# A change to a kernel

A Trainium2 kernel in raw Bass. Each change is traced through the code before it is run; then its result is given, and at the end why.

## The inputs

From the reference program:

~~~python
kernel_name = 'mk_gps_d1_gnn_r8_b9fd58'
~~~

The reference program's inputs, by name, type and shape:

~~~text
x: float32 [1250, 512]
src: int32 [20000]
dst: int32 [20000]
edge_attr_8: float32 [20000, 8]
L0_gnn_Wq: float32 [512, 512]
L0_gnn_bq: float32 [512]
L0_gnn_Wk: float32 [512, 512]
L0_gnn_bk: float32 [512]
L0_gnn_Wv: float32 [512, 512]
L0_gnn_bv: float32 [512]
L0_gnn_Wo: float32 [512, 512]
L0_gnn_bo: float32 [512]
L0_mix_w_qkv: float32 [1536, 512]
L0_mix_w_out: float32 [512, 512]
L0_mix_gamma: float32 [512]
L0_ffn_Wg: float32 [512, 8]
L0_ffn_W1: float32 [8, 512, 1024]
L0_ffn_b1: float32 [8, 1024]
L0_ffn_W2: float32 [8, 1024, 512]
L0_ffn_b2: float32 [8, 512]
~~~

## The kernel

This version passes the check below. Parts that the changes do not touch are left out, as marked.

~~~python
import numpy as np
import concourse.bass as bass
from concourse import mybir
from contextlib import ExitStack
F32, BF16, I32 = mybir.dt.float32, mybir.dt.bfloat16, mybir.dt.int32
F32R = mybir.dt.float32r
ALU, ACT, AX = mybir.AluOpType, mybir.ActivationFunctionType, mybir.AxisListType
P = 128
N, D = 1250, 512
HEADS, DK = 8, 64
E = 20000
NT = (N + P - 1) // P
NPAD = NT * P
LAST = N - (NT - 1) * P
KC = D // P
EPS = 1e-5
EP = 125
ET = E // EP
EG = 4
GROUPS = ET // EG
# ... lines 21 to 26 stand in the diff
ROWS = N + E // S
RT = (ROWS + P - 1) // P
MG = (RT + 3) // 4
REC = 2 + HEADS
BIG = 1e30
NOBODY = 1e6
NONODE = 4096.0
YW = DK + 1
NE, HID = 8, 1024
HC = HID // P
TOPK = 2
XT = (TOPK * N + NE * (P - 1) + NE) // P
# ... lines 39 to 41 left out
class Steps:
    def __init__(self, eng, sem):
        self.eng, self.sem, self.done, self.base, self.k = eng, sem, 0, None, 0
    def link(self, ins):
        ins.then_inc(self.sem, 1)
        self.k += 1
        self.eng.wait_ge(self.sem, self.k + (self.done if self.base is None else self.base))
# ... lines 49 to 56 left out
def gps_layer(nc, x, src, dst, edge_attr, Wq, bq, Wk, bk, Wv, bv, Wo, bo, w_qkv, w_out, gamma,
              Wg, W1, b1, W2, b2, out):
    ctx = ExitStack()
    with ctx:
        base = ((nc.sbuf_base + 63) // 64) * 64
        def at(name, kb, shape, dt=F32):
            return place(name, shape, dt, base + int(kb * KB))
# ... lines 64 to 67 left out
        def sem(name):
            return ctx.enter_context(nc.semaphore(name))
# ... lines 70 to 85 left out
        bias_q = at("bias_q", 6, [P, D])
        bias_k = at("bias_k", 8, [P, D])
        bias_v = at("bias_v", 10, [P, D])
# ... lines 89 to 94 left out
        before = at("before", 97, [P, 2, EG, P], BF16)
# ... lines 96 to 104 left out
        onehot_loT = at("onehot_loT", 128, [P, ET, P], BF16)
        onehot_hi = at("onehot_hi", 168, [P, ET, NT], BF16)
# ... lines 107 to 109 left out
        first_b = at("first_b", 191.5, [P, ET, 2, NT], BF16)
# ... lines 111 to 114 left out
        parts = at("parts", 174, [P, ET, 2])
# ... lines 116 to 128 left out
        XNT = at("XNT", 36, [P, KC, NPAD])
        Wqkv = at("Wqkv", 56, [P, 3, KC, D])
        send = [at(f"send{j}", 80 + 2 * j, [P, D]) for j in range(2)]
        xn = [at(f"xn{j}", 84 + 2 * j, [P, D]) for j in range(2)]
        XNs = at("XNs", 88, [P, KC, P])
        raw = at("raw", 56, [P, 12, D])
# ... lines 135 to 156 left out
        table = at("table", 6, [P, RT, S, REC])
        YR = at("YR", 44, [P, RT, HEADS, YW])
# ... lines 159 to 161 left out
        logit = at("logit", 145.125, [P, KVB, S, HEADS])
        prob = at("prob", 145.625, [P, KVB, S, HEADS])
        rowmax = at("rowmax", 143.5625, [P, RT, HEADS])
        rowfloor = at("rowfloor", 146.125, [P, HEADS])
# ... lines 166 to 173 stand in the diff
        Y = at("Y", 176, [P, NT + 1, HEADS, YW])
        yden = at("yden", 202, [P, NT, HEADS])
# ... lines 176 to 179 left out
        hn = at("hn", 72, [P, NT, D])
# ... lines 181 to 190 left out
        pos_i = at("pos_i", 193.75, [P, TOPK, NT], I32)
# ... lines 192 to 202 left out
        W1_s = at("W1_s", 124, [P, 2, 2, KC * HID], F32R)
        W2_s = at("W2_s", 60, [P, 2, 2, HC * D], F32R)
# ... lines 205 to 209 left out
        back = at("back", 36, [P, 4, D])
        psum = ctx.enter_context(nc.psum_tensor("psum", [P, 8, 512], F32))
        bank = [psum[:, i, :] for i in range(8)]
        def bf(b):
            return bank[b][:, 0:256].bitcast(BF16)
        sent_h = nc.dram_tensor("tokens_by_expert", [XT * P, D], F32, kind="Internal").ap()
        got_y = nc.dram_tensor("expert_rows", [XT * P, D], F32, kind="Internal").ap()
        q_dram = nc.dram_tensor("q_rows", [NPAD, D], F32, kind="Internal").ap()
        x_dram = nc.dram_tensor("residual", [NPAD, D], F32, kind="Internal").ap()
        kv_dram = nc.dram_tensor("kv_rows", [NPAD, 2 * D], F32, kind="Internal").ap()
        table_d = nc.dram_tensor("sorted_edges", [RT * P * S, REC], F32, kind="Internal").ap()
        names = """consts edges_in pad_ready x_in empty_ready empty_out onehot_lo_ready loT_psum loT_ready
            same_psum before_ready counts_psum counts_ready first_ready rowcount_ready prefix_psum
            found_psum places_ready staged dve gp xn_ready tr_psum tr_done unit_psum send_ready
# ... lines 224 to 234 stand in the diff
        gath = [sem(f"gathered{j}") for j in range(KVB)]
        sent = [sem(f"sent{j}") for j in range(2)]
        hrow_in = [sem(f"hrow_in{j}") for j in range(2)]
        y_out = [sem(f"y_out{j}") for j in range(2)]
# ... lines 239 to 245 stand in the diff
            assert GROUPS == TURN * NT
            for g in range(TURN):
                step(g, 0, g, max(0, 2 - g), 0)
            with eng.Fori(1, NT - 1) as n:
# ... lines 250 to 256 left out
        def _(sp):
# ... lines 258 to 261 left out
            sp.dma_start(src_i[0:EP, :], src.rearrange("(p t) -> p t", t=ET)).then_inc(q.edges_in, 16)
            sp.dma_start(dst_i[0:EP, :], dst.rearrange("(p t) -> p t", t=ET)).then_inc(q.edges_in, 16)
            sp.dma_start(att[0:EP, :], edge_attr.rearrange("(p t) h -> p (t h)", t=ET)).then_inc(q.edges_in, 16)
            for i, w in enumerate((Wq, Wk, Wv)):
                sp.dma_start(Wqkv[:, i, :, :], w.rearrange("(k p) d -> p k d", p=P)).then_inc(wts["wqkv"], 16)
            def row(to, b, arrived):
                sp.dma_start(to[:, :], b.rearrange("(a d) -> a d", a=1).broadcast_to([P, D])).then_inc(arrived, 16)
            for t, b in ((bias_q, bq), (bias_k, bk), (bias_v, bv), (bias_o, bo)):
                row(t, b, wts["bias"])
            sp.wait_ge(q.empty_ready, 1)
            sp.dma_start(table_d.rearrange("(p r) c -> p (r c)", p=P), empty[:, :, :]).then_inc(q.empty_out, 16)
            sp.wait_ge(q.zero_ready, 1)
# ... lines 274 to 286 stand in the diff
                sp.wait_ge(scat[j], 16 * (ET // 2))
            sp.dma_start(table[:, :, :, :], table_d.rearrange("(t p s) c -> p t (s c)", p=P, s=S)
                         .rearrange("p t (s c) -> p t s c", s=S)).then_inc(wts["table"], 16)
            for i in range(NT):
                sp.wait_ge(q.x_done, i + 1)
# ... lines 292 to 295 left out
            sp.dma_start(Wo_s[:, :, :], Wo.rearrange("(k p) d -> p k d", p=P)).then_inc(wts["wo"], 16)
            def load_up(e):
                sp.dma_start(W1_s[:, (e + 1) % 2, 1, :].bitcast(F32).rearrange("p (k h) -> p k h", k=KC),
                             W1[e, :, :].rearrange("(k p) h -> p k h", p=P)).then_inc(w1_in[e % 2], 16)
            def load_down(e):
                sp.dma_start(W2_s[:, (e + 1) % 2, 1, :].bitcast(F32).rearrange("p (k d) -> p k d", k=HC),
                             W2[e, :, :].rearrange("(k p) d -> p k d", p=P)).then_inc(w2_in[e % 2], 16)
# ... lines 303 to 310 left out
            sp.dma_start(Wg_s[:, :, :], Wg.rearrange("(k p) e -> p k e", p=P)).then_inc(wts["wg"], 16)
            sp.wait_ge(q.owners_ready, 1)
            for e in range(2):
                load_bias(b2_s, b2, e, b2_in)
            sp.wait_ge(q.tokens_sent, 16 * NT * TOPK)
            load_down(1)
            for e in range(2, NE):
                last = sp.value_load(tile_end_i[0:1, e - 2:e - 1], min_val=1, max_val=XT)
                sp.wait_ge(q.hid_psum, last)
                load_up(e)
                sp.wait_ge(q.hid_biased, last)
                load_bias(b1_s, b1, e, b1_in)
                sp.wait_ge(q.ye_psum, last)
                load_down(e)
                sp.wait_ge(q.ye_ready, last + 2)
                load_bias(b2_s, b2, e, b2_in)
            for i in range(NT):
                sp.wait_ge(q.combined, TOPK * (i + 1))
# ... lines 329 to 331 left out
        def _(gp):
# ... lines 333 to 361 left out
            gp.memset(empty[:, :, 2:REC], -BIG).then_inc(q.empty_ready, 1)
            gp.wait_ge(q.places_ready, 1)
            gp.wait_ge(q.empty_out, 16)
            def scatter(n, b, left):
# ... lines 366 to 369 left out
                gp.tensor_copy(stage_r[b][:, :, :], records[:, bass.ds(n * SG, SG), :]).then_inc(q.staged, 1)
                gp.wait_ge(q.staged, n + 1)
                apart(gp)
                for j in range(SG):
                    gp.indirect_dma_start(table_d, bass.IndirectOffsetOnAxis(ap=stage_i[b][0:EP, j:j + 1], axis=0),
                                          stage_r[b][0:EP, j, :], None,
                                          bounds_check=RT * P * S - 1, oob_is_err=False).then_inc(scat[b], 16)
# ... lines 377 to 385 left out
                gp.wait_ge(q.kv_zero, b + 1)
# ... lines 387 to 394 stand in the diff
                gp.wait_ge(q.idx_ready, t + 1)
                apart(gp)
                gp.indirect_dma_start(QG[b][:, :], None, q_dram,
                                      bass.IndirectOffsetOnAxis(ap=idx[b][:, S:S + 1], axis=0),
                                      bounds_check=N - 1, oob_is_err=False).then_inc(gath[b], 16)
                for s in range(S):
                    gp.indirect_dma_start(KV[b][:, s, :], None, kv_dram,
                                          bass.IndirectOffsetOnAxis(ap=idx[b][:, s:s + 1], axis=0),
                                          bounds_check=N - 1, oob_is_err=False).then_inc(gath[b], 16)
# ... lines 404 to 408 left out
            with gp.Fori(0, (RT - KVB) // KVB) as n:
# ... lines 410 to 412 left out
                    gather(n * KVB + u + KVB, u)
# ... lines 414 to 450 stand in the diff
                    gp.wait_ge(q.combined, m - 3)
                gp.indirect_dma_start(back[:, m % 4, :], None, got_y, bass.IndirectOffsetOnAxis(ap=pos_i[:, k, i:i + 1], axis=0),
                                      bounds_check=XT * P - 1, oob_is_err=False).then_inc(back_in[m % 4], 16)
        @block.scalar
        def _(act):
            act.wait_ge(q.consts, 1)
            act.wait_ge(q.var_ready, 1)
            act.activation(rstd[:, :], mv[:, :, 1], ACT.Sqrt, bias=eps_c[:, :]).then_inc(q.std_ready, 1)
            def transposed(g, to):
                act.wait_ge(q.tr_psum, g + 1)
                act.copy(to, bank[g % 2][:, :].rearrange("p (a b) -> p a b", a=KC)).then_inc(q.tr_done, 1)
            for i in range(NT):
                transposed(i, XNT[:, :, i * P:(i + 1) * P])
            act.wait_ge(q.tr_done, NT)
            act.copy(XNs[:, :, :], XNT[:, :, 0:P]).then_inc(q.xs_ready, 1)
            def sort_act(g, n, u, first, last):
                if not last:
                    act.wait_ge(q.loT_psum, g + 1)
# ... lines 469 to 475 stand in the diff
                    act.wait_ge(q.counts_psum, g - 1)
                    apart(act)
                    bk = bank[4 + u % 2]
                    act.copy(count[:, bass.ds((g - 2) * EG, EG), :], bk[:, 0:EG * NT].rearrange("p (a b) -> p a b", a=EG))
                    act.copy(within[:, bass.ds((g - 2) * EG, EG), :],
# ... lines 481 to 488 stand in the diff
            for g in range(12):
                transposed(NT + 4 + g, mixT[:, :, g * P:(g + 1) * P])
            for i in range(NT):
                act.wait_ge(q.q_sub, i + 1)
                act.activation(qs[i % 2][:, :], qs[i % 2][:, :], ACT.Exp).then_inc(q.q_exp, 1)
                if i >= 1:
                    act.wait_ge(q.qt_psum, i)
                    act.copy(QT[:, :, (i - 1) * P:i * P], bank[(i - 1) % 2][:, :].rearrange("p (a b) -> p a b", a=KC)).then_inc(q.qt_done, 1)
            act.wait_ge(q.qt_psum, NT)
            act.copy(QT[:, :, (NT - 1) * P:NPAD], bank[(NT - 1) % 2][:, :].rearrange("p (a b) -> p a b", a=KC)).then_inc(q.qt_done, 1)
# ... lines 499 to 503 left out
            for i in range(NT):
                act.wait_ge(q.ke_psum, i + 1)
                act.copy(KE[0:rows_of(i), i, :], bank[i % 2][0:rows_of(i), :]).then_inc(q.ke_done, 1)
            for i in range(NT):
                act.wait_ge(q.mixvar_ready, i + 1)
                act.activation(rstd[:, i:i + 1], mv[:, i, 1:2], ACT.Sqrt, bias=eps_c[:, :]).then_inc(q.mixstd_ready, 1)
            act.wait_ge(q.x_done, NT)
# ... lines 511 to 520 left out
            def copy_rows(t, b):
                act.wait_ge(q.y_psum, t + 1)
                apart(act)
                act.copy(YR[:, bass.ds(t, 1), :, 0:DK],
                         bank[b][:, :].rearrange("p (a h d) -> p a h d", a=1, h=HEADS)).then_inc(q.y_copied, 1)
            exp_rows(0, 0)
            with act.Fori(0, RT // KVB) as n:
# ... lines 528 to 530 left out
            copy_rows(RT - 1, (RT - 1) % KVB)
            for g in range(MG):
# ... lines 533 to 538 stand in the diff
                act.wait_ge(q.yt_psum, i + 1)
                act.copy(YT[:, :, i * P:(i + 1) * P], bank[i % 2][:, :].rearrange("p (a b) -> p a b", a=KC)).then_inc(q.yt_done, 1)
            act.wait_ge(q.var_ready, 2)
            act.activation(rstd[:, :], mv[:, :, 1], ACT.Sqrt, bias=eps_c[:, :]).then_inc(q.std_ready, 1)
            for i in range(NT):
                act.wait_ge(q.ht_psum, i + 1)
                act.copy(HT[:, :, i * P:(i + 1) * P], bank[i % 2][:, :].rearrange("p (a b) -> p a b", a=KC)).then_inc(q.ht_done, 1)
# ... lines 546 to 555 left out
            def tokens_high(i, b, more=True):
# ... lines 557 to 560 left out
                act.copy(hTt[:, b, 0, :, :], bank[0][:, :].rearrange("p (a b) -> p a b", a=KC)).then_inc(q.th_high, 1)
            def hidden(i, b):
# ... lines 563 to 565 left out
                act.copy(hidT[:, 0, :, :], psum[:, 3:5, :].rearrange("p a (c n) -> p (a c) n", c=4)).then_inc(q.hidT_high, 1)
            act.wait_ge(q.tokens_sent, 16 * NT * TOPK)
# ... lines 568 to 584 left out
        def _(pe):
# ... lines 586 to 596 left out
            pe.wait_ge(wts["wqkv"], 48)
            def sort_pe(g, n, u, first, last):
                if not last:
                    pe.wait_ge(q.onehot_lo_ready, g + 1)
                    for c in range(EG):
                        mm = nc.tensor.transpose(bf(u % 2)[:, c * P:(c + 1) * P], onehot_lo[:, u, c, :], identb[:, :])
                    mm.then_inc(q.loT_psum, 1)
# ... lines 604 to 612 stand in the diff
                    if not isinstance(g, int) or g >= 4:
                        pe.wait_ge(q.counts_ready, g - 3)
# ... lines 615 to 655 stand in the diff
                if u >= 2:
                    pe.wait_ge(q.lin_done, u - 1)
                for c in range(KC):
                    mm = nc.tensor.matmul(bank[2 + u % 2][:, :], XNT[:, c, i * P:(i + 1) * P], w_of(c), start=c == 0, stop=c == KC - 1)
# ... lines 660 to 709 left out
            pe.wait_ge(q.x_done, NT)
# ... lines 711 to 723 left out
            pe.wait_ge(q.nodes_ready, 1)
            pe.wait_ge(q.y_copied, RT + KVB)
# ... lines 726 to 732 stand in the diff
                for t in ts:
                    mm = nc.tensor.transpose(bank[2 + g % 2][0:HEADS, (t % 4) * P:(t % 4 + 1) * P], nodes8[:, t, :], ident[:, :])
                mm.then_inc(q.lt_psum, 1)
            pe.wait_ge(q.m_scan, 1)
# ... lines 737 to 755 stand in the diff
                if i >= 2:
                    pe.wait_ge(q.yt_done, i - 1)
# ... lines 758 to 760 left out
            pe.wait_ge(wts["wo"], 16)
# ... lines 762 to 768 left out
            for i in range(NT):
                pe.wait_ge(q.h_ready, i + 1)
                if i >= 2:
                    pe.wait_ge(q.ht_done, i - 1)
                for c in range(KC):
                    mm = nc.tensor.transpose(bank[i % 2][:, c * P:(c + 1) * P], hn[:, i, c * P:(c + 1) * P], ident[:, :])
                mm.then_inc(q.ht_psum, 1)
            pe.wait_ge(wts["wg"], 16)
            pe.wait_ge(q.wo_done, NT)
            pe.wait_ge(q.ht_done, NT)
# ... lines 779 to 782 left out
            pe.wait_ge(q.both_ready, 1)
            nc.tensor.matmul(bank[3][:, 0:NT * NE], low_f[:, :], both[:, :, :].rearrange("p t e -> p (t e)"), start=True, stop=True)
            nc.tensor.matmul(bank[4][:, 0:NT * NE], ones_f[:, :], both[:, :, :].rearrange("p t e -> p (t e)"), start=True, stop=True).then_inc(q.ranks_psum, 1)
            pe.wait_ge(q.owners_ready, 1)
# ... lines 787 to 842 left out
        def _(dve):
# ... lines 844 to 854 left out
            for i in range(NT):
                if i >= 2:
                    dve.wait_ge(q.tr_psum, i - 1)
                V_.tensor_scalar(xn[i % 2][:, :], X[:, i, :], mv[:, i, 0:1], rstd[:, i:i + 1], ALU.subtract, ALU.mult).then_inc(q.xn_ready, 1)
# ... lines 859 to 864 left out
            v.link(V_.tensor_tensor(onehot_hi[:, :, :], iota10[:, :].unsqueeze(1).broadcast_to([P, ET, NT]),
                                    hi_b[:, :].unsqueeze(2).broadcast_to([P, ET, NT]), ALU.is_equal))
            V_.tensor_copy(records[:, :, 0], dst_i[:, :])
# ... lines 868 to 877 stand in the diff
                        dve.wait_ge(q.counts_psum, g - 3)
                    V_.tensor_tensor(onehot_lo[:, u, :, :], iotab[:, :].unsqueeze(1).broadcast_to([P, EG, P]),
                                     lo_b[:, bass.ds(g * EG, EG)].unsqueeze(2).broadcast_to([P, EG, P]), ALU.is_equal).then_inc(q.onehot_lo_ready, 1)
                if not first:
                    dve.wait_ge(q.same_psum, g - 1)
                    if not isinstance(g, int) or g >= 4:
# ... lines 884 to 890 stand in the diff
            dve.wait_ge(q.counts_ready, ET // EG)
# ... lines 892 to 895 left out
            v.link(V_.tensor_scalar(deg[:, :], upto[:, ET - 1, :], float(S - 1), None, ALU.add))
            v.link(V_.tensor_copy(deg_i[:, :], deg[:, :]))
# ... lines 898 to 903 stand in the diff
            v.link(V_.tensor_copy(tot[:, :], bank[3][:, NT:2 * NT]))
            v.link(V_.tensor_tensor_scan(blk0[:, :], tot[:, :], zeros_r[:, 0:NT], 0.0, ALU.add, ALU.add))
            v.link(V_.tensor_tensor(blk0[:, :], blk0[:, :], tot[:, :], ALU.subtract))
            v.link(V_.tensor_tensor(start4[:, :], rows_in[:, :], blk0[:, :], ALU.add))
# ... lines 908 to 918 stand in the diff
                v.enter(n, 4)
                for b in range(2):
                    g = n * 2 + b
                    dve.wait_ge(q.found_psum, g + 1)
                    v.link(V_.tensor_tensor(found[:, :, :, :], bank[6 + b][:, 0:LG * 2 * NT].rearrange("p (a b c) -> p a b c", a=LG, b=2),
                                            onehot_hi[:, bass.ds(g * LG, LG), :].unsqueeze(2).broadcast_to([P, LG, 2, NT]), ALU.mult))
                    v.link(V_.tensor_reduce(parts[:, bass.ds(g * LG, LG), :], found[:, :, :, :], AX.X, ALU.add))
                    dve.nop().then_inc(q.parts_ready, 1)
            v.leave(ET // LG // 2)
            dve.wait_ge(q.parts_ready, ET // LG)
            v.link(V_.scalar_tensor_tensor(place_f[:, :], parts[:, :, 0], 256.0, parts[:, :, 1], ALU.mult, ALU.add))
            v.link(V_.tensor_tensor(place_f[:, :], place_f[:, :], ranks[:, :], ALU.add))
# ... lines 931 to 936 stand in the diff
            v.link(V_.tensor_scalar(block_f[:, :], block_f[:, :], -1.0, None, ALU.add))
            v.link(V_.tensor_scalar(nodebase[:, :], block_f[:, :], float(P), None, ALU.mult))
            v.link(V_.tensor_copy(block_i[:, :], block_f[:, :]))
            def q_finish(i):
# ... lines 941 to 945 left out
                V_.tensor_tensor(t, t, qrec[:, :].unsqueeze(2).broadcast_to([P, HEADS, DK]), ALU.mult).then_inc(q.q_ready, 1)
# ... lines 947 to 977 left out
            for c in range(KC):
                dve.wait_ge(q.m_psum, c + 1)
                V_.tensor_scalar(Mx[:, c, :], bank[4 + c % 2][:, :], krec[:, c:c + 1], None, ALU.mult).then_inc(q.m_ready, 1)
            dve.wait_ge(wts["gamma"], 16)
            def mix_finish(i):
# ... lines 983 to 985 left out
                V_.tensor_scalar(m, bank[2 + i % 3][:, :], mv[:, i, 0:1], rstd[:, i:i + 1], ALU.subtract, ALU.mult).then_inc(q.mix_copied, 1)
                dve.wait_ge(q.mix_copied, i + 1)
                v.link(V_.tensor_tensor(m, m, gamma_b[:, :], ALU.mult))
                V_.tensor_tensor(X[:, i, :], X[:, i, :], m, ALU.add).then_inc(q.x_done, 1)
                dve.wait_ge(q.x_done, i + 1)
# ... lines 991 to 998 left out
            dve.wait_ge(wts["table"], 16)
# ... lines 1000 to 1003 left out
            def logits(t, b):
# ... lines 1005 to 1011 left out
                V_.tensor_tensor(lg, lg, rowfloor[:, :].unsqueeze(1).broadcast_to([P, S, HEADS]), ALU.subtract).then_inc(q.logit_ready, 1)
            def weigh(t, b):
                dve.wait_ge(q.prob_ready, t + 1)
                p, val = prob[:, b, :, :], KV[b][:, :, D:2 * D].rearrange("p s (h d) -> p s h d", h=HEADS)
                V_.tensor_tensor(val[:, 0:SD], val[:, 0:SD], p[:, 0:SD].unsqueeze(3).broadcast_to([P, SD, HEADS, DK]), ALU.mult).then_inc(q.pv_ready, 1)
# ... lines 1017 to 1029 left out
            dve.wait_ge(q.den_ready, RT)
            v.link(V_.tensor_copy(nodes8[:, :, :], table[:, :, 0, 1:2].broadcast_to([P, RT, HEADS])))
# ... lines 1032 to 1047 stand in the diff
            dve.wait_ge(q.m_back, 1)
            v.link(V_.tensor_scalar(Mrow[:, :, :], bank[4][:, 0:RT * HEADS].rearrange("p (t h) -> p t h", h=HEADS), -BIG / 10, None, ALU.max))
            V_.tensor_tensor(rowmax[:, :, :], rowmax[:, :, :], Mrow[:, :, :], ALU.subtract).then_inc(q.w_ready, 1)
            v.link(V_.memset(Y[:, :, :, :], 0.0))
            dve.wait_ge(q.w_exp, 1)
            dve.nop().then_inc(q.merged, 2)
            def node_onehot(t, j):
                V_.tensor_scalar(onehot_n[:, j, :], iota256[:, :], node_off[:, bass.ds(t, 1)], None, ALU.is_equal).then_inc(q.onehot_n_ready, 1)
# ... lines 1056 to 1077 left out
            for i in range(NT):
                V_.tensor_tensor(YN[:, i, :].rearrange("p (h d) -> p h d", h=HEADS), Y[:, i, :, 0:DK],
                                 yden[:, i, :].unsqueeze(2).broadcast_to([P, HEADS, DK]), ALU.mult).then_inc(q.yn_ready, 1)
# ... lines 1081 to 1091 left out
            for i in range(NT):
                V_.tensor_scalar(hn[:, i, :], X[:, i, :], mv[:, i, 0:1], rstd[:, i:i + 1], ALU.subtract, ALU.mult).then_inc(q.h_ready, 1)
# ... lines 1094 to 1116 left out
            V_.tensor_tensor(both[:, :, :], both[:, :, :], over(valid), ALU.mult).then_inc(q.both_ready, 1)
            v.link(V_.tensor_tensor(picked[:, :, :, :], pick[:, :, :, :], rp[:, :, :].unsqueeze(1).broadcast_to([P, TOPK, NT, NE]), ALU.mult))
            v.link(V_.tensor_reduce(gate[:, :, :], picked[:, :, :, :], AX.X, ALU.add))
            dve.wait_ge(q.ranks_psum, 1)
# ... lines 1121 to 1144 left out
            v.link(V_.tensor_scalar(owner_f[:, :], owner_f[:, :], NE - 1.0, None, ALU.min))
            v.link(V_.tensor_copy(owner_i[:, :], owner_f[:, :]))
            v.link(V_.tensor_scalar(owner_slot[:, :], owner_i[:, :], 1, None, ALU.bitwise_and))
            v.link(V_.tensor_scalar(owner_slot[:, :], owner_slot[:, :], 0, None, ALU.is_equal))
# ... lines 1149 to 1154 stand in the diff
                V_.tensor_tensor(hTt[:, b, 1, :, :], bank[0][:, :].rearrange("p (a b) -> p a b", a=KC), hTt[:, b, 0, :, :].bitcast(F32),
                                 ALU.subtract).then_inc(q.th_ready, 1)
            def hidden_bias(i, b):
                slot = dve.value_load(owner_slot[0:1, bass.ds(i, 1)], min_val=0, max_val=1)
                dve.wait_ge(q.hid_psum, i + 1)
                V_.tensor_tensor(hid[:, b, :], psum[:, 1:3, :].rearrange("p a n -> p (a n)"),
                                 b1_s[:, bass.ds(slot, 1), :].rearrange("p a n -> p (a n)"), ALU.add).then_inc(q.hid_biased, 1)
# ... lines 1162 to 1194 left out
            for m in range(NT * TOPK):
# ... lines 1196 to 1198 left out
                if k:
                    dve.wait_ge(q.combined, m)
                V_.scalar_tensor_tensor(X[0:r, i, :], back[0:r, m % 4, :], gate[0:r, k, i:i + 1], X[0:r, i, :],
                                        ALU.mult, ALU.add).then_inc(q.combined, 1)
# ... lines 1203 to 1220 left out
~~~

## The check

Each version is built for the chip and then run in the instruction-level simulator with its race detector on. The run must end, and the outputs must be finite and agree with the reference within bounds. A version can fail by a data race, a semaphore race, a deadlock, NaN or inf, wrong values, a read of memory that it has not written, or a refusal by the build. The simulator fills memory that was never written with NaN and refuses most reads of bytes that still belong to an earlier tile.

## Change 1, to the kernel above

~~~diff
--- before.py
+++ after.py
@@ -21,6 +21,7 @@
 TURN = 4
 KVB = 4
 SD = 2
+VA = 5
 SG = 10
 LG = 16
 S = 4
@@ -166,8 +167,8 @@
         idx = [at(f"idx{b}", 13.6875 + 0.03125 * b, [P, S + 1], I32) for b in range(KVB)]
         nodes8 = at("nodes8", 202, [P, RT, HEADS])
         LT = at("LT", 148, [HEADS, RT * P])
-        seg = at("seg", 173.25, [HEADS, RT * P + 1])
-        nodes_c = at("nodes_c", 198.4375, [HEADS, 4 * P + 1])
+        seg = at("seg", 172.75, [HEADS, RT * P + 1])
+        nodes_c = [at(f"nodes_c{j}", 197.375 + 2.125 * j, [HEADS, 4 * P + 1]) for j in range(2)]
         node_off = at("node_off", 205.5, [P, RT])
         Mrow = at("Mrow", 202, [P, RT, HEADS])
         onehot_n = at("onehot_n", 148, [P, 4, 2 * P])
@@ -224,11 +225,11 @@
             kt_psum kmax_ready kt_exp ke_psum ke_done q_sub q_exp q_ready qt_psum qt_done ctx_psum
             ctx_ready m_psum m_ready mix_psum mix_copied mixvar_ready mixstd_ready var_ready
             std_ready kv_zero idx_ready pv_act logit_ready prob_ready pv_ready y_psum y_copied lt_psum
-            lt_done nodes_ready seg_chunk m_back m_scan w_ready w_exp onehot_n_ready yr_scaled
+            lt_done nodes_ready seg_chunk seg_scaled nodes_in m_back m_scan w_ready w_exp onehot_n_ready yr_scaled
             merge_psum merged yn_ready yt_psum yt_done wo_psum wo_done x_away x_back xs_ready
             lin_psum lin_done zero_ready zero_out den_ready parts_ready weights_split th_high hidT_high tokens_sent
             th_psum th_ready hid_psum hid_biased hid_ready hidT_psum hidT_ready ye_psum ye_ready
-            owners_ready both_ready ranks_psum combined back_zero x_done h_ready ht_psum ht_done
+            owners_ready both_ready ranks_psum combined  x_done h_ready ht_psum ht_done
             r_psum r_ready r_exp out_done records_ready act_passed pool_passed""".split()
         q = {n: sem(n) for n in names}
         scat = [sem(f"scattered{j}") for j in range(2)]
@@ -239,7 +240,7 @@
         w1_in, w2_in, b1_in, b2_in, cast = (
             [sem(f"{n}{j}") for j in range(2)] for n in ("w1_in", "w2_in", "b1_in", "b2_in", "high_parts"))
         back_in = [sem(f"back_in{j}") for j in range(4)]
-        wts = {n: sem("in_" + n) for n in ("wqkv", "raw", "rawo", "bias", "gamma", "table", "wo", "wg")}
+        wts = {n: sem("in_" + n) for n in ("wqkv", "raw", "raw2", "rawo", "bias", "gamma", "table", "wo", "wg")}
         q = type("Semaphores", (), q)
         block = ctx.enter_context(nc.Block())
         def in_turns(eng, step):
@@ -274,13 +275,16 @@
             sp.dma_start(sent_h.rearrange("(t p) d -> p t d", p=P), zero_rows[:, :].unsqueeze(1).broadcast_to([P, XT, D])).then_inc(q.zero_out, 16)
             sp.wait_ge(q.empty_out, 16)
             sp.dma_start(raw_o[:, :, :], w_out.rearrange("(g p) d -> p g d", p=P)).then_inc(wts["rawo"], 16)
+            q_rows, kv_rows = (d.rearrange("(t p) d -> p t d", p=P) for d in (q_dram, kv_dram))
             with sp.Fori(0, NT) as n:
-                for u in range(3):
-                    rows = (q_dram if u == 0 else kv_dram).rearrange("(t p) d -> p t d", p=P)[:, bass.ds(n, 1), :] \
-                        .rearrange("p a d -> p (a d)")
-                    sp.wait_ge(q.send_ready, n * 3 + u + 1)
-                    sp.dma_start(rows if u == 0 else rows[:, (u - 1) * D:u * D], send[u % 2][:, :]).then_inc(sent[u % 2], 16)
-            sp.dma_start(raw[:, :, :], w_qkv.rearrange("(g p) d -> p g d", p=P)).then_inc(wts["raw"], 16)
+                for u, rows in enumerate((q_rows, kv_rows[:, :, 0:D])):
+                    sp.wait_ge(q.send_ready, n * 2 + u + 1)
+                    sp.dma_start(rows[:, bass.ds(n, 1), :].rearrange("p a d -> p (a d)"), send[u][:, :]).then_inc(sent[u], 16)
+            sp.dma_start(raw[:, 0:8, :], w_qkv[0:8 * P, :].rearrange("(g p) d -> p g d", p=P)).then_inc(wts["raw"], 16)
+            for i in range(NT):
+                sp.wait_ge(q.send_ready, 2 * NT + i + 1)
+                sp.dma_start(kv_rows[:, i, D:2 * D], send[i % 2][:, :]).then_inc(sent[i % 2], 16)
+            sp.dma_start(raw[:, 8:12, :], w_qkv[8 * P:12 * P, :].rearrange("(g p) d -> p g d", p=P)).then_inc(wts["raw2"], 16)
             sp.wait_ge(q.places_ready, 1)
             row(gamma_b, gamma, wts["gamma"])
             for j in range(2):
@@ -387,8 +391,8 @@
             for b in range(KVB - 1):
                 clear(b)
             gp.wait_ge(wts["table"], 16)
-            gp.wait_ge(sent[0], 16 * 2 * NT)
-            gp.wait_ge(sent[1], 16 * NT)
+            for j in range(2):
+                gp.wait_ge(sent[j], 16 * 3 * NT // 2)
             def gather(t, b):
                 gp.tensor_copy(idx[b][:, 0:S], table[:, bass.ds(t, 1), :, 0].rearrange("p a s -> p (a s)"))
                 gp.tensor_copy(idx[b][:, S:S + 1], table[:, bass.ds(t, 1), 0, 1]).then_inc(q.idx_ready, 1)
@@ -414,37 +418,41 @@
             for t in range(RT // KVB * KVB, RT):
                 gp.wait_ge(q.y_psum, t - KVB + 1)
                 gather(t, t % KVB)
+            for g in range(MG):
+                gp.wait_ge(q.seg_chunk, g + 1)
+                a = seg[:, 4 * P * g:min(4 * P * g + 4 * P, RT * P)]
+                gp.tensor_scalar(a, a, -BIG, None, ALU.mult).then_inc(q.seg_scaled, 1)
             gp.wait_ge(q.w_exp, 1)
             with gp.Fori(0, RT) as t:
                 y = YR[:, bass.ds(t, 1), :, :].rearrange("p a h d -> p (a h) d")
                 gp.tensor_tensor(y, y, rowmax[:, bass.ds(t, 1), :].rearrange("p a h -> p (a h)").unsqueeze(2)
                                  .broadcast_to([P, HEADS, YW]), ALU.mult).then_inc(q.yr_scaled, 1)
-            gp.wait_ge(q.owners_ready, 1)
-            for i in range(NT):
-                for k in range(TOPK):
-                    gp.indirect_dma_start(sent_h, bass.IndirectOffsetOnAxis(ap=pos_i[:, k, i:i + 1], axis=0), hn[:, i, :], None,
-                                          bounds_check=XT * P - 1, oob_is_err=False).then_inc(q.tokens_sent, 16)
-            def split(e, n, parts, width):
-                b, half = (e + 1) % 2, width // 2
+            def split_weights(e, n):
+                b, parts, half = (e + 1) % 2, (W1_s, W2_s)[n], KC * HID // 2
+                if e >= 2 or n == 0:
+                    gp.wait_ge((b1_in, b2_in)[n][e % 2], 16 * (e // 2 + 1))
+                gp.wait_ge((w1_in, w2_in)[n][e % 2], 16 * (e // 2 + 1))
                 for j in range(2):
                     o = slice(j * half, (j + 1) * half)
                     gp.dma_start(parts[:, b, 0, o], parts[:, b, 1, o].bitcast(F32)).then_inc(cast[j], 16)
                 for j in range(2):
                     o = slice(j * half, (j + 1) * half)
-                    gp.wait_ge(cast[j], 16 * (n + 1))
+                    gp.wait_ge(cast[j], 16 * (2 * e + n + 1))
                     i = gp.tensor_tensor(parts[:, b, 1, o], parts[:, b, 1, o].bitcast(F32), parts[:, b, 0, o].bitcast(F32), ALU.subtract)
                 i.then_inc(q.weights_split, 1)
-            for e in range(NE):
-                gp.wait_ge(b1_in[e % 2], 16 * (e // 2 + 1))
-                gp.wait_ge(w1_in[e % 2], 16 * (e // 2 + 1))
-                split(e, 2 * e, W1_s, KC * HID)
-                gp.wait_ge(b2_in[e % 2], 16 * (e // 2 + 1))
-                gp.wait_ge(w2_in[e % 2], 16 * (e // 2 + 1))
-                split(e, 2 * e + 1, W2_s, HC * D)
+            for e, n in ((0, 0), (0, 1), (1, 0)):
+                split_weights(e, n)
+            gp.wait_ge(q.owners_ready, 1)
+            for i in range(NT):
+                for k in range(TOPK):
+                    gp.indirect_dma_start(sent_h, bass.IndirectOffsetOnAxis(ap=pos_i[:, k, i:i + 1], axis=0), hn[:, i, :], None,
+                                          bounds_check=XT * P - 1, oob_is_err=False).then_inc(q.tokens_sent, 16)
+            split_weights(1, 1)
+            for e in range(2, NE):
+                for n in range(2):
+                    split_weights(e, n)
             gp.wait_ge(y_out[0], 16 * ((XT + 1) // 2))
             gp.wait_ge(y_out[1], 16 * (XT // 2))
-            gp.memset(back[:, :, :], 0.0).then_inc(q.back_zero, 1)
-            gp.wait_ge(q.back_zero, 1)
             for m in range(NT * TOPK):
                 i, k = divmod(m, TOPK)
                 if m >= 4:
@@ -469,7 +477,7 @@
                     apart(act)
                     act.copy(onehot_loT[:, bass.ds(g * EG, EG), :], bf(u % 2).rearrange("p (a b) -> p a b", a=EG)).then_inc(q.loT_ready, 1)
                 if not last and u == 3 and not (isinstance(n, int) and n == NT - 1):
-                    act.wait_ge(q.unit_psum, n * 3 + 3)
+                    act.wait_ge(q.unit_psum, n * 2 + 2)
                     apart(act)
                     act.copy(XNs[:, :, :], XNT[:, :, bass.ds(n * P + P, P)]).then_inc(q.xs_ready, 1)
                 if not first:
@@ -481,8 +489,8 @@
                              bk[:, EG * NT:2 * EG * NT].rearrange("p (a b) -> p a b", a=EG)).then_inc(q.counts_ready, 1)
             in_turns(act, sort_act)
             act.wait_ge(q.rowcount_ready, 1)
-            act.wait_ge(sent[0], 16 * 2 * NT)
-            act.wait_ge(sent[1], 16 * NT)
+            for j in range(2):
+                act.wait_ge(sent[j], 16 * 3 * NT // 2)
             act.wait_ge(q.zero_out, 16)
             for g in range(4):
                 transposed(NT + g, WoT[:, :, g * P:(g + 1) * P])
@@ -533,6 +541,9 @@
                 w = min(4 * P, RT * P - 4 * P * g)
                 act.wait_ge(q.lt_psum, g + 1)
                 act.copy(LT[:, 4 * P * g:4 * P * g + w], bank[g % 2][0:HEADS, 0:w]).then_inc(q.lt_done, 1)
+                if g >= 2:
+                    act.wait_ge(q.seg_chunk, g - 1)
+                act.copy(nodes_c[g % 2][:, 1:w + 1], bank[2 + g % 2][0:HEADS, 0:w]).then_inc(q.nodes_in, 1)
             act.wait_ge(q.w_ready, 1)
             act.activation(rowmax[:, :, :], rowmax[:, :, :], ACT.Exp).then_inc(q.w_exp, 1)
             for i in range(NT):
@@ -604,9 +615,8 @@
                 if first != 2 and last != 2:
                     pe.wait_ge(q.loT_ready, g)
                     for c in range(EG):
-                        t = bass.ds((g - 1) * EG + c, 1)
-                        mm = nc.tensor.matmul(bank[2 + (u - 1) % 2][:, c * P:(c + 1) * P], onehot_loT[:, t, :].rearrange("p a b -> p (a b)"),
-                                              onehot_loT[:, t, :].rearrange("p a b -> p (a b)"), start=True, stop=True)
+                        low = onehot_loT.rearrange("p (g c) b -> p g c b", c=EG)[:, bass.ds(g - 1, 1), c, :].rearrange("p a b -> p (a b)")
+                        mm = nc.tensor.matmul(bank[2 + (u - 1) % 2][:, c * P:(c + 1) * P], low, low, start=True, stop=True)
                     mm.then_inc(q.same_psum, 1)
                 if not first:
                     pe.wait_ge(q.before_ready, g - 1)
@@ -615,41 +625,55 @@
                     for lhs, off in ((onehot_lo[:, (u - 2) % TURN, :, :], 0), (before[:, u % 2, :, :], EG)):
                         for c in range(EG):
                             mm = nc.tensor.matmul(bank[4 + u % 2][:, (off + c) * NT:(off + c + 1) * NT], lhs[:, c, :],
-                                                  onehot_hi[:, bass.ds((g - 2) * EG + c, 1), :].rearrange("p a b -> p (a b)"),
+                                                  onehot_hi.rearrange("p (g c) b -> p g c b", c=EG)[:, bass.ds(g - 2, 1), c, :]
+                                                  .rearrange("p a b -> p (a b)"),
                                                   start=True, stop=True)
                     mm.then_inc(q.counts_psum, 1)
-                if u < 3 and not last:
+                if u < 2 and not last:
                     if u == 0:
                         pe.wait_ge(q.xs_ready, n + 1)
-                    if u == 0 and not (isinstance(n, int) and n == 0):
-                        pe.wait_ge(q.send_ready, n * 3)
-                    if u == 2:
-                        pe.wait_ge(q.send_ready, n * 3 + 1)
+                        if not isinstance(n, int) or n > 0:
+                            pe.wait_ge(q.send_ready, n * 2)
                     for c in range(KC):
-                        mm = nc.tensor.matmul(bank[6 + u % 2][:, :], XNs[:, c, :], Wqkv[:, u, c, :], start=c == 0, stop=c == KC - 1)
+                        mm = nc.tensor.matmul(bank[6 + u][:, :], XNs[:, c, :], Wqkv[:, u, c, :], start=c == 0, stop=c == KC - 1)
                     mm.then_inc(q.unit_psum, 1)
             in_turns(pe, sort_pe)
+            pe.wait_ge(q.counts_ready, GROUPS)
+            def values(i):
+                if i >= 2:
+                    pe.wait_ge(q.send_ready, 2 * NT + i - 1)
+                for c in range(KC):
+                    mm = nc.tensor.matmul(bank[4 + i % 2][:, :], XNT[:, c, i * P:(i + 1) * P], Wqkv[:, 2, c, :], start=c == 0, stop=c == KC - 1)
+                mm.then_inc(q.unit_psum, 1)
+            values(0)
             pe.wait_ge(q.rowcount_ready, 1)
             nc.tensor.matmul(bank[3][:, 0:NT], low_f[:, :], rows_f[:, :], start=True, stop=True)
             nc.tensor.matmul(bank[3][:, NT:2 * NT], ones_f[:, :], rows_f[:, :], start=True, stop=True).then_inc(q.prefix_psum, 1)
+            for i in range(1, VA):
+                values(i)
+            pe.wait_ge(q.first_ready, 1)
+            pe.wait_ge(q.send_ready, 2 * NT)
+            def look_up(g, b):
+                for c in range(LG):
+                    mm = nc.tensor.matmul(bank[6 + b][:, c * 2 * NT:(c + 1) * 2 * NT],
+                                          onehot_loT[:, g * LG + c, :],
+                                          first_b[:, g * LG + c, :, :].rearrange("p a b -> p (a b)"),
+                                          start=True, stop=True)
+                mm.then_inc(q.found_psum, 1)
+            look_up(0, 0)
+            look_up(1, 1)
+            for g in range(2, ET // LG):
+                pe.wait_ge(q.parts_ready, g - 1)
+                look_up(g, g % 2)
+            for i in range(VA, NT):
+                values(i)
             pe.wait_ge(wts["rawo"], 16)
             for g in range(4):
                 transpose_tile(NT + g, raw_o[:, g, :])
-            pe.wait_ge(q.first_ready, 1)
-            def look_up(g, b):
-                for c in range(LG):
-                    mm = nc.tensor.matmul(bank[6 + b][:, c * 2 * NT:(c + 1) * 2 * NT],
-                                          onehot_loT[:, bass.ds(g * LG + c, 1), :].rearrange("p a b -> p (a b)"),
-                                          first_b[:, bass.ds(g * LG + c, 1), :, :].rearrange("p a b c -> p (a b c)"), start=True, stop=True)
-                mm.then_inc(q.found_psum, 1)
-            look_up(0, 0)
-            look_up(1, 1)
-            with pe.Fori(0, ET // LG // 2 - 1) as n:
-                for b in range(2):
-                    pe.wait_ge(q.parts_ready, n * 2 + b + 1)
-                    look_up(n * 2 + b + 2, b)
             pe.wait_ge(wts["raw"], 16)
             for g in range(12):
+                if g == 8:
+                    pe.wait_ge(wts["raw2"], 16)
                 transpose_tile(NT + 4 + g, raw[:, g, :])
             pe.wait_ge(q.tr_done, NT + 16)
             def project(u, i, w_of):
@@ -726,7 +750,7 @@
             for g in range(MG):
                 if g >= 2:
                     pe.wait_ge(q.lt_done, g - 1)
-                    pe.wait_ge(q.seg_chunk, g - 1)
+                    pe.wait_ge(q.nodes_in, g - 1)
                 ts = range(4 * g, min(RT, 4 * g + 4))
                 for t in ts:
                     nc.tensor.transpose(bank[g % 2][0:HEADS, (t % 4) * P:(t % 4 + 1) * P], rowmax[:, t, :], ident[:, :])
@@ -737,19 +761,20 @@
             for t in range(RT):
                 mm = nc.tensor.transpose(bank[4][:, t * HEADS:(t + 1) * HEADS], LT[:, t * P:(t + 1) * P], ident[0:HEADS, 0:HEADS])
             mm.then_inc(q.m_back, 1)
-            def merge(t, j):
+            def merge(t, j, n=None):
+                rows = YR[:, t:t + 1] if n is None else YR[:, 0:RT // 4 * 4].rearrange("p (n j) h d -> p n j h d", j=4)[:, bass.ds(n, 1), j]
                 pe.wait_ge(q.onehot_n_ready, t + 1)
                 pe.wait_ge(q.yr_scaled, t + 1)
                 pe.wait_ge(q.merged, t + 1)
                 for b in range(2):
                     for h in range(2):
                         mm = nc.tensor.matmul(bank[4 * (j % 2) + 2 * b + h][:, 0:4 * YW], onehot_n[:, j, b * P:(b + 1) * P],
-                                              YR[:, bass.ds(t, 1), 4 * h:4 * h + 4, :].rearrange("p a h d -> p (a h d)"),
+                                              rows[:, :, 4 * h:4 * h + 4, :].rearrange("p a h d -> p (a h d)"),
                                               start=True, stop=True)
                 mm.then_inc(q.merge_psum, 1)
             with pe.Fori(0, RT // 4) as n:
                 for j in range(4):
-                    merge(n * 4 + j, j)
+                    merge(n * 4 + j, j, n)
             merge(RT - 1, 0)
             for i in range(NT):
                 pe.wait_ge(q.yn_ready, i + 1)
@@ -868,10 +893,14 @@
             V_.tensor_copy(records[:, :, 1], src_i[:, :])
             V_.tensor_copy(records[:, :, 2:REC], att[:, :].rearrange("p (t h) -> p t h", h=HEADS)).then_inc(q.records_ready, 1)
             def send_rows(n, u):
-                dve.wait_ge(q.unit_psum, n * 3 + u + 1)
-                if not (isinstance(n, int) and n == 0 and u < 2):
-                    dve.wait_ge(sent[u % 2], (n * 32, n * 16, n * 32 + 16)[u])
-                V_.tensor_tensor(send[u % 2][:, :], bank[6 + u % 2][:, :], (bias_q, bias_k, bias_v)[u][:, :], ALU.add).then_inc(q.send_ready, 1)
+                dve.wait_ge(q.unit_psum, n * 2 + u + 1)
+                if not isinstance(n, int) or n > 0:
+                    dve.wait_ge(sent[u], n * 16)
+                V_.tensor_tensor(send[u][:, :], bank[6 + u][:, :], (bias_q, bias_k)[u][:, :], ALU.add).then_inc(q.send_ready, 1)
+            def send_values(i):
+                dve.wait_ge(q.unit_psum, 2 * NT + i + 1)
+                dve.wait_ge(sent[i % 2], 16 * (NT + i // 2))
+                V_.tensor_tensor(send[i % 2][:, :], bank[4 + i % 2][:, :], bias_v[:, :], ALU.add).then_inc(q.send_ready, 1)
             def sort_dve(g, n, u, first, last):
                 if not last:
                     if not isinstance(g, int) or g >= TURN:
@@ -884,7 +913,7 @@
                         dve.wait_ge(q.counts_psum, g - 3)
                     V_.tensor_tensor(before[:, u % 2, :, :], bank[2 + u % 2].rearrange("p (a b) -> p a b", a=EG),
                                      lowb[:, :].unsqueeze(1).broadcast_to([P, EG, P]), ALU.mult).then_inc(q.before_ready, 1)
-                if u > 0 and not last:
+                if u in (1, 2) and not last:
                     send_rows(n, u - 1)
             dve.wait_ge(wts["bias"], 64)
             in_turns(dve, sort_dve)
@@ -898,6 +927,7 @@
             v.link(V_.tensor_scalar(deg_i[:, :], deg_i[:, :], S.bit_length() - 1, None, ALU.logical_shift_right))
             v.link(V_.tensor_copy(deg[:, :], deg_i[:, :]))
             V_.tensor_scalar(rows_f[:, :], deg[:, :], 1.0, None, ALU.max).then_inc(q.rowcount_ready, 1)
+            send_values(0)
             v.link(V_.tensor_tensor(first_f[:, :, :], upto[:, :, :], count[:, :, :], ALU.subtract))
             dve.wait_ge(q.prefix_psum, 1)
             v.link(V_.tensor_copy(rows_in[:, :], bank[3][:, 0:NT]))
@@ -908,11 +938,15 @@
             v.link(V_.tensor_scalar(start4[:, :], start4[:, :], float(S), None, ALU.mult))
             v.link(V_.tensor_tensor(first_f[:, :, :], first_f[:, :, :], start4[:, :].unsqueeze(1).broadcast_to([P, ET, NT]), ALU.add))
             v.link(V_.tensor_copy(first_i[:, :, :], first_f[:, :, :]))
+            send_values(1)
             v.link(V_.tensor_scalar(halves_i[:, :, :], first_i[:, :, :], 8, None, ALU.logical_shift_right))
             v.link(V_.tensor_copy(first_b[:, :, 0, :], halves_i[:, :, :]))
+            send_values(2)
             v.link(V_.tensor_scalar(halves_i[:, :, :], first_i[:, :, :], 255, None, ALU.bitwise_and))
             v.link(V_.tensor_copy(first_b[:, :, 1, :], halves_i[:, :, :]))
             dve.nop().then_inc(q.first_ready, 1)
+            for i in range(3, VA):
+                send_values(i)
             v.link(V_.tensor_tensor(within[:, :, :], within[:, :, :], onehot_hi[:, :, :], ALU.mult))
             v.link(V_.tensor_reduce(ranks[:, :], within[:, :, :], AX.X, ALU.add))
             with dve.Fori(0, ET // LG // 2) as n:
@@ -931,6 +965,8 @@
             dve.wait_ge(q.records_ready, 1)
             v.link(V_.tensor_copy(place_i[:, :], place_f[:, :]))
             dve.nop().then_inc(q.places_ready, 1)
+            for i in range(VA, NT):
+                send_values(i)
             v.link(V_.tensor_tensor(cmp_b[:, :, :], blk0[:, :].unsqueeze(1).broadcast_to([P, RT, NT]),
                                     tile0[:, :].unsqueeze(2).broadcast_to([P, RT, NT]), ALU.is_le))
             v.link(V_.tensor_reduce(block_f[:, :], cmp_b[:, :, :], AX.X, ALU.add))
@@ -1032,16 +1068,17 @@
             v.link(V_.tensor_tensor(node_off[:, :], table[:, :, 0, 1], nodebase[:, :], ALU.subtract))
             dve.nop().then_inc(q.nodes_ready, 1)
             dve.wait_ge(q.y_psum, RT)
-            V_.memset(seg[:, RT * P:RT * P + 1], -BIG)
-            v.link(V_.memset(nodes_c[:, 0:1], -1.0))
+            v.link(V_.memset(nodes_c[0][:, 0:1], -1.0))
             for g in range(MG):
                 w = min(4 * P, RT * P - 4 * P * g)
                 dve.wait_ge(q.lt_psum, g + 1)
-                V_.tensor_copy(nodes_c[:, 1:w + 1], bank[2 + g % 2][0:HEADS, 0:w]).then_inc(q.seg_chunk, 1)
-                dve.wait_ge(q.seg_chunk, g + 1)
-                v.link(V_.tensor_tensor(seg[:, 4 * P * g:4 * P * g + w], nodes_c[:, 1:w + 1], nodes_c[:, 0:w], ALU.not_equal))
-                v.link(V_.tensor_scalar(seg[:, 4 * P * g:4 * P * g + w], seg[:, 4 * P * g:4 * P * g + w], -BIG, None, ALU.mult))
-                v.link(V_.tensor_copy(nodes_c[:, 0:1], nodes_c[:, w:w + 1]))
+                here = nodes_c[g % 2]
+                dve.wait_ge(q.nodes_in, g + 1)
+                if g:
+                    v.link(V_.tensor_copy(here[:, 0:1], nodes_c[1 - g % 2][:, 4 * P:4 * P + 1]))
+                V_.tensor_tensor(seg[:, 4 * P * g:4 * P * g + w], here[:, 1:w + 1], here[:, 0:w], ALU.not_equal).then_inc(q.seg_chunk, 1)
+            dve.wait_ge(q.seg_scaled, MG)
+            v.link(V_.memset(seg[:, RT * P:RT * P + 1], -BIG))
             dve.wait_ge(q.lt_done, MG)
             v.link(V_.tensor_tensor_scan(LT[:, :], seg[:, 0:RT * P], LT[:, :], -BIG, ALU.add, ALU.max))
             V_.tensor_tensor_scan(LT[:, ::-1], seg[:, 1:RT * P + 1][:, ::-1], LT[:, ::-1], -BIG, ALU.add, ALU.max).then_inc(q.m_scan, 1)
@@ -1149,6 +1186,8 @@
             v.link(V_.tensor_scalar(owner_f[:, :], owner_f[:, :], 2.0, 1.0, ALU.mult, ALU.add))
             v.link(V_.tensor_copy(owner_need[:, :], owner_f[:, :]))
             dve.nop().then_inc(q.owners_ready, 1)
+            for j in range(2):
+                dve.wait_ge(b2_in[j], 16)
             dve.nop().then_inc(q.ye_ready, 2)
             def tokens_low(i, b):
                 dve.wait_ge(q.th_high, i + 1)
~~~

### Trace

1. Hunks, in order.
 - Constants: `VA = 5`. `seg` moves from 173.25 to 172.75, and `nodes_c` becomes two buffers at 197.375 and 199.5.
 - Names: adds `seg_scaled`, `nodes_in` and `raw2`; drops `back_zero`.
 - SP: q/k rows leave in the `Fori` over two send buffers, value rows in a later loop; `raw` loads as 0:8 and 8:12.
 - Pool: new `sent` totals, a `seg` scaling loop, three weight splits ahead of the token scatter, and no memset of `back`.
 - ACT: `unit_psum` at `n * 2 + 2`, `sent` totals, and a copy into `nodes_c`.
 - PE: static rearranges, two units a turn on banks 6 and 7, `values` on banks 4 and 5, unrolled look-ups, `raw2`, `nodes_in`, and `merge` with `n`.
 - DVE: `send_rows`, `send_values`, the `seg` loop, and waits on `b2_in`.

2. Space. ROWS = 1250 + 5000 = 6250, so RT = 49 and MG = 13. `LT` takes 6272 x 4 = 25088 B = 24.5 KiB: 148 to 172.5. `seg` takes 25092 B: 172.75 to 197.254. `nodes_c[0]` takes 2052 B: 197.375 to 199.379, and `nodes_c[1]` ends at 201.504. `nodes8` begins at 202. These printed neighbours are disjoint. Others at 199.5 to 201.5 are left out.

3. q/k sending. PE at turn n, u = 0 waits `send_ready >= 2n`, so banks 6 and 7 are drained. DVE sends at u = 1 and 2, waiting `unit_psum >= 2n+1` and `2n+2`. For reuse of `send[u]` it waits `sent[u] >= 16n`, which is DMA n-1 complete. ACT refills `XNs` at u = 3 after `unit_psum >= 2n+2`. For n = 0, a middle n = 5 (10; 11, 12; 80) and n = 9 (18; 19, 20; 144) the counts agree.

4. Values. PE waits `counts_ready >= 40` before writing bank 4, so ACT's last reads of banks 4 and 5 are over. `values(2)` waits 21, which is `send_values(0)`; `values(9)` waits 28, which is `send_values(7)`. DVE's `send_values(i)` waits `sent[i % 2] >= 16 * (10 + i//2)`: 160 for i = 0, 224 for i = 9. Each semaphore ends at 16 x 15 = 240, and `16 * 3 * NT // 2` is 240.

5. Can PE and DVE block each other here? DVE does `send_values(0)` after `rowcount_ready`; PE issues `values(0)` before waiting for it. `send_values(1)` and `(2)` precede `first_ready`, and PE issues `values(1..4)` before waiting on that. `values(4)` needs 23, which is `send_values(2)`, ahead of `first_ready`. Look-ups 2 to 9 wait `parts_ready` 1 to 8 from the DVE loop; `values(5)` comes after them and `send_values(5)` after `places_ready`. There is no cycle.

6. Does `raw` overwrite live weights? `Wqkv` spans 56 to 80 with the value weights at 72 to 80. `raw[:, 0:8, :]` covers 56 to 72 and follows `send_ready` 20, after every q/k product. `raw[:, 8:12, :]` follows 30. PE waits `raw2` before tile 8. `table` (6 to 13.66) overlaps `bias_v`, but its DMA stands after the wait for 30 on SP.

7. Look-ups write banks 6 and 7 after `pe.wait_ge(q.send_ready, 2 * NT)`, so the q/k reads are done. ACT's transposed writes need later PE transposes, so `onehot_loT` has been read by then.

8. `nodes_c`, the new two-buffer path. ACT: `if g >= 2: act.wait_ge(q.seg_chunk, g - 1)`, then `act.copy(nodes_c[g % 2][:, 1:w + 1], ...)` with `nodes_in`. DVE in iteration g waits `nodes_in >= g + 1`, copies `nodes_c[1 - g % 2][:, 4 * P:4 * P + 1]` into `here[:, 0:1]`, then compares and raises `seg_chunk` to g + 1.

9. Is the carried column protected? Buffer 0 is filled at g = 0 and compared in DVE iteration 0 (`seg_chunk` = 1). Its column 512 is read again in DVE iteration 1, by the carry copy. ACT at g = 2 writes columns 1 to 512 of buffer 0 after only `seg_chunk >= 1`. That value stands after iteration 0 and says nothing of iteration 1's carry copy.

10. Another path from that DVE copy to ACT's g = 2 write? ACT waits `lt_psum >= 3`. PE's g = 2 waits `lt_done >= 1` and `nodes_in >= 1`, both raised by ACT at g = 0. DVE's own link semaphore is waited only by DVE. Pool's `seg_scaled` is waited only by DVE. The earlier ACT copies (`nodes_in` = 2) release the DVE read but do not wait for it. So nothing orders the read of column 512 before the overwrite. For a middle trip, g = 6: ACT waits `seg_chunk >= 5` (iterations 0 to 4), while iteration 5 reads `nodes_c[0]` column 512. The last trip, g = 12, has w = 128 and leaves column 512 alone. The overlap exists for g = 2 to 11.

11. Does timing hide it? ACT first copies 512 columns to `LT`, so the small DVE copy is probably earlier and the value probably right. ACT and DVE are independent streams that the Trainium skill's architecture page says synchronize only through semaphores, so this is likelihood and not order.

12. `seg` scaling: Pool waits `seg_chunk >= g+1` and scales chunk g in place; DVE writes disjoint chunks, then waits `seg_scaled >= 13` before the last-column memset and the scans. PSUM banks 2 and 3 are reused after `nodes_in >= g - 1`, which is ACT's read at g - 2. Both close.

13. Splits. W1 needs `w1_in` and W2 needs `w2_in`. `split_weights(1, 1)` writes 60 to 76, crossing `hn` (72 to 92), but its `w2_in[1]` DMA is issued after `tokens_sent`. The `cast` count `2 * e + n + 1` runs 1, 2, 3, 4, matching the issue order. The skipped bias waits are taken by DVE on `b2_in[j] >= 16`. The waits of `load_up(0)`, `load_up(1)` and `load_down(0)` are left out, so the parts-0 regions cannot be settled.

14. `back` without the memset: the consumer reads `back[0:r, ...]`. The line defining r is left out; `rows_of` elsewhere suggests valid rows only. A possible NaN here would come far later.

15. Weighing: the carry column of `nodes_c` is an unordered read and write across two engines in ten trips, independent of left-out lines. It is met well before the expert phase. The earlier hunks close on counted waits. The forecast is a data race reported between DVE's carry copy and ACT's copy at g = 2.

Verdict before the run: it fails with a data race (chance of passing: 9 in 100).

### Result

The version failed with a data race.

~~~text
RaceCondition: Single-core race (core 0)
WRITE(nodes_c0_162) without proper synchronization with prior op READ(nodes_c0_162) which is DVE instruction #763, but this WRITE is only synchronized with DVE instructions through #762.
Prior Instruction I-6295 : DVE TensorCopy wait:S[nodes_in]>=2 out=[dt.float32@nodes_c1_163_set:[[513, 8], [1, 1]]] in=[dt.float32@nodes_c0_162_set+512:[[513, 8], [1, 1]]]  update:S[dve]++1
Current Instruction I-1782 : ACT TensorCopy wait:S[seg_chunk]>=1 out=[dt.float32@nodes_c0_162_set+1:[[513, 8], [1, 512]]] in=[dt.float32@psum_set+1024:[[4096, 8], [1, 512]]]  update:S[nodes_in]++1
~~~

## Trying a fix

Steps 9 and 10 found this fault: the message's DVE #763 is the carry copy after `nodes_in>=2`, and ACT's g = 2 write waits only `seg_chunk>=1`. This repair makes ACT wait for iteration g - 1, whose linked carry copy precedes its `seg_chunk` increment.

~~~diff
--- before.py
+++ after.py
@@ -543,5 +543,5 @@
                 act.copy(LT[:, 4 * P * g:4 * P * g + w], bank[g % 2][0:HEADS, 0:w]).then_inc(q.lt_done, 1)
                 if g >= 2:
-                    act.wait_ge(q.seg_chunk, g - 1)
+                    act.wait_ge(q.seg_chunk, g)
                 act.copy(nodes_c[g % 2][:, 1:w + 1], bank[2 + g % 2][0:HEADS, 0:w]).then_inc(q.nodes_in, 1)
             act.wait_ge(q.w_ready, 1)
~~~

At g = 2 ACT now waits for `seg_chunk` 2, raised by the compare that follows the linked read of `nodes_c[0]` column 512. The same holds up to g = 12. No cycle arises: DVE iteration g - 1 needs `nodes_in` g and `lt_psum` g, both supplied before ACT blocks at g. The remaining risk is a later fault hidden so far, in the early weight splits or in `back` without its memset, where deciding lines are left out. Chance of passing: 82 in 100.

The patched version passed the check.

The run confirms that the report is gone and that no other shows in the simulator; the patched version was not run on a chip. The patch cures the fault but adds more order than needed: for g >= 2, ACT's `nodes_c` copy no longer overlaps DVE's compare of trip g - 1, which reads the other buffer. A separate semaphore raised by the carry copy, waited for beside the old `seg_chunk` count, would add only the order of that read. Both buffers, and ACT's earlier `LT` copy, remain.

## Why change 1 failed

The rule comes from the message, whose read is DVE's and whose write is ACT's: a write by one engine must be synchronized with every prior read of the same bytes by another engine, and a count raised before the last such read cannot do that.

Before the change, one `nodes_c` was written and read by DVE alone, with waits between.

A chip is exposed too: the architecture page orders engines only through semaphores. At g = 2 a late carry would take the entry of position 1535 (chunk 2's last) instead of that of position 511 and could misplace a segment boundary. How often is not run.

The trace in hindsight. The forecast was right, by the true cause. Step 9 decided it, and step 10 ruled out other paths. Its range is right: g = 2 to 11 is ten trips, since g = 12 has w = 128.

Step 13 is incomplete in "writes 60 to 76": `split_weights(1, 1)` has b = 0, so its DMA writes 60 to 76 and its subtraction writes 76 to 92. All of `hn` (72 to 92) is inside, and the quoted `tokens_sent` order still covers it.

Step 11 is a likelihood. Steps 2, 13 and 14 left doubts on unseen lines: neighbours at 199.5 to 201.5, the early weight loads, and r for `back`. The patched version keeps all three, so the simulator had no objection to them; that settles nothing on a chip.

To carry over. When one buffer becomes two and its writer moves to another engine, list every read of each half, the carry into the next trip included, and check that each of them is complete before the new writer's waits, direct or through other engines, can all pass.
